# A change to a kernel

A Trainium2 kernel in raw Bass. Each change is traced through the code before it is run; then its result is given, and at the end why.

## The inputs

From the reference program:

~~~python
kernel_name = 'mk_early_fusion_d1_tok_img768_r4_2a2ab4'
~~~

The reference program's inputs, by name, type and shape:

~~~text
x: float32 [32, 3, 96, 96]
txt: float32 [32, 128, 192]
L0_tok_ln1_g: float32 [768]
L0_tok_ln1_b: float32 [768]
L0_tok_W_lin: float32 [768, 192]
L0_tok_b_lin: float32 [192]
L0_tok_ln2_g: float32 [192]
L0_tok_ln2_b: float32 [192]
L0_tok_pos_embedding: float32 [1, 37, 192]
L0_tok_cls_token: float32 [1, 1, 192]
L0_attn_Wq: float32 [192, 192]
L0_attn_bq: float32 [192]
L0_attn_Wk: float32 [192, 192]
L0_attn_bk: float32 [192]
L0_attn_Wv: float32 [192, 192]
L0_attn_bv: float32 [192]
L0_ffn_ln1_g: float32 [192]
L0_ffn_ln1_b: float32 [192]
L0_ffn_in_w: float32 [576, 192]
L0_ffn_in_b: float32 [576]
L0_ffn_out_w: float32 [192, 192]
L0_ffn_out_b: float32 [192]
L0_ffn_mlp_w1: float32 [192, 768]
L0_ffn_mlp_b1: float32 [768]
L0_ffn_mlp_w2: float32 [768, 192]
L0_ffn_mlp_b2: float32 [192]
L0_ffn_ln2_g: float32 [192]
L0_ffn_ln2_b: float32 [192]
L0_ffn_gate_w: float32 [4, 192]
L0_ffn_gate_b: float32 [4]
L0_ffn_exp_w1: float32 [4, 192, 768]
L0_ffn_exp_b1: float32 [4, 768]
L0_ffn_exp_w2: float32 [4, 768, 192]
L0_ffn_exp_b2: float32 [4, 192]
~~~

## The kernel

This version passes the check below. Parts that the changes do not touch are left out, as marked.

~~~python
from contextlib import ExitStack
import numpy as np
import concourse.bass as bass
from concourse import mybir
F32 = mybir.dt.float32
F32R = mybir.dt.float32r
ALU = mybir.AluOpType
ACT = mybir.ActivationFunctionType
AX_X = mybir.AxisListType.X
I32 = mybir.dt.int32
P = 128
B = 32
# ... lines 13 to 15 left out
S = NIMG + NTXT
SE = S + S % 2
D = 192
DA = D + 1
PD = 768
HID = 768
# ... lines 22 to 25 left out
PAIRS = B // 2
KP = PD // P
KH = HID // P
KD = (128, 64)
KA = (128, 65)
EPS = 1e-5
TB = 120
TG = 4
GT = TB * TG
GROUPS = B * S // GT
# ... lines 36 to 43 left out
FULL = (ROWS * TOPK) // GT
HALVES = NE - 1
TILES = FULL + HALVES
# ... lines 47 to 50 left out
BLOCKS = LIST_ROWS // GT
FILL = 3
assert BLOCKS % FILL == 0 and BLOCKS // FILL == PAIRS - 1
FILLED = 16 * (BLOCKS + 1)
# ... lines 55 to 85 left out
        self.sem, self.eng, self.base, self.k = sem, eng, 0, 0
# ... lines 87 to 95 left out
def build_program(nc, a, out):
    ctx = ExitStack()
    def sem(name):
        return ctx.enter_context(nc.semaphore(name))
    def sb(stack, name, shape, dt=F32):
        return stack.enter_context(nc.sbuf_tensor(name, shape, dt))
# ... lines 102 to 106 left out
    PS = ctx.enter_context(nc.psum_tensor("PS", [P, 8, 512], F32))
# ... lines 108 to 111 left out
    b1c = sb(ctx, "b1c", [P, NF, KH])
    g2c = sb(ctx, "g2c", [P, 2])
    b2c = sb(ctx, "b2c", [P, 2])
    gwf = sb(ctx, "gwf", [P, 2, NE])
    gbb = sb(ctx, "gbb", [P, NE])
    token_id = sb(ctx, "token_id", [TB, GROUPS, TG], I32)
    one = ExitStack()
# ... lines 119 to 160 left out
    setup = ExitStack()
# ... lines 162 to 166 left out
    setup.close()
    runs = {}
    for tensor, cols in ((setup_consts, SETUP_COLS), (consts, CONST_COLS)):
        at = 0
# ... lines 171 to 197 left out
    XNTS = (XNT, XNTB)
    sb(one, "gap", [P, 4310 - 2 * PD - KP * P - (1 + PTILES) * D - 9 * PTILES])
    rw1 = sb(one, "rw1", [P, NF, 2, HID])
    rw2 = sb(one, "rw2", [P, NF, KH, D])
    rb2 = sb(one, "rb2", [1, D])
    one.close()
    two = ctx
    w1r = sb(two, "w1r", [P, 3, 4, HID], F32R)
    stage = ExitStack()
    w1s = sb(stage, "w1s", [P, 2, 4, HID], F32R)
    stage.close()
# ... lines 209 to 213 left out
    w2r = sb(two, "w2r", [P, NF, KH, 2 * D], F32R)
    b2r = sb(two, "b2r", [P, D], F32R)
# ... lines 216 to 218 left out
    earlier = sb(two, "earlier", [TB, TB], F32R)
# ... lines 220 to 241 left out
    tile_i = sb(two, "tile_i", [TB, TILES])
    tile_rows = sb(two, "tile_rows", [TB, TILES])
# ... lines 244 to 247 left out
    ntile = sb(two, "ntile", [TB, NE])
    ahead = sb(two, "ahead", [TB, LISTS])
    jump = sb(two, "jump", [TB, LISTS])
    full = sb(two, "full", [TB, NE])
    taken = sb(two, "taken", [TB, NE])
    left = sb(two, "left", [TB, LISTS])
    lists_at = sb(two, "lists_at", [TB, (LATE + HALVES) * LISTS])
    of_list = sb(two, "of_list", [TB, LATE + HALVES, LISTS])
    tile_expert = sb(two, "tile_expert", [TB, TILES])
    tile_start = sb(two, "tile_start", [TB, TILES])
    one_hot = sb(two, "one_hot", [TB, TILES, NE])
    plan = sb(two, "plan", [TB, 2, TILES], I32)
    cs4 = sb(two, "cs4", [TB, TG, NE])
    cs = sb(two, "cs", [TB, TILES, TG])
    ids = sb(two, "ids", [TB, TILES, TG], I32)
# ... lines 263 to 268 stand in the diff
    sb(two, "spare_two", [P, 2 * TG * D - TG * RC - 480 - (3 * NE * NE + 4 * NE + 2 * HALVES + 1 + 2 * (LATE + HALVES) * LISTS
                                                           - NE * NE - TILES * (2 * NE - 1) - 12)])
    X = sb(two, "X", [TB, XBUF, TG, D])
    GF = sb(two, "GF", [P, 3, GT])
    GH0 = sb(two, "GH0", [P, KH, GT], F32R)
    GL0 = sb(two, "GL0", [P, KH, GT], F32R)
    R1 = sb(two, "R1", [TB, TG, RC])
    R2 = sb(two, "R2", [TB, TG, RC])
    R = (R0, R1, R2)
    GH1 = sb(two, "GH1", [P, KH, GT], F32R)
    GL1 = sb(two, "GL1", [P, KH, GT], F32R)
    XT = sb(two, "XT", [P, 2, GT], F32R)
    GH, GL = (GH0, GH1), (GL0, GL1)
    setup_in = sem("setup_in")
    const_in = sem("const_in")
# ... lines 284 to 313 left out
    pool_step = sem("pool_step")
# ... lines 315 to 331 left out
    h1_stored = sem("h1_stored")
# ... lines 333 to 367 left out
    filled = sem("filled")
# ... lines 369 to 371 left out
    actT_ready = sem("actT_ready")
    zfT_ps = sem("zfT_ps")
    zf_ready = sem("zf_ready")
# ... lines 375 to 382 left out
    up_ps = sem("up_ps")
    gelu_ready = sem("gelu_ready")
    high_ready = sem("high_ready")
    hid_ready = sem("hid_ready")
    down_ps = sem("down_ps")
    down_read = sem("down_read")
    var2_ready = sem("var2_ready")
    rstd2_ready = sem("rstd2_ready")
    z2_ready = sem("z2_ready")
    base_stored = [sem(f"base_stored{b}") for b in range(XBUF)]
    plan_ready = sem("plan_ready")
    rows_in = [sem("rows_in0"), sem("rows_in1")]
    w1_stored = sem("w1_stored")
    w1_in = [sem("w1_in0"), sem("w1_in1")]
    meta_ready = sem("meta_ready")
# ... lines 398 to 403 stand in the diff
    def patch_bank(t):
        return 0 if t == 6 else 4
    def token_bank(t):
        return {PTILES - 2: 1, PTILES - 1: 5}.get(t, 2 + t % 2)
    def copies_up_to(g, on_act):
        return sum((k in ON_ACT) == on_act for k in range(g + 1))
    def probT_views(g):
        u, c = g // 3, g % 3
        t, r = TILE_OF[u // 2], u % 2
        src = PS[:, 4 + g % 2, 0:3 * P]
        dst = PT[:, 3 * r + c, :, :]
        if t < 2:
# ... lines 416 to 421 stand in the diff
        return 4 if n < GROUPS - 2 else 7
    def xbuf(i):
        return (i + 1) % 2
    block = ctx.enter_context(nc.Block())
    NVEC = 13
    def bc(ap, n):
        return ap.rearrange("(o d) -> o d", o=1).to_broadcast([n, ap.shape[-1]])
    @block.sync
    def _(sp):
        def load_patches(t):
            if t >= PBUF:
                sp.wait_ge(xnT_ps, t - PBUF + 1)
            sp.dma_start(XPS[t % PBUF][:, :], a["patches"][P * t:P * t + P, :]).then_inc(patches_in[t % PBUF], 16)
        def load_text(i):
            sp.dma_start(H[:, 0:2, :], a["txt"][bass.ds(2 * i, 2)].rearrange("b p d -> p b d")).then_inc(txt_in, 16)
# ... lines 437 to 458 left out
        for k in range(2):
            sp.dma_start(ow[64 * k:P, k, :], a["out_wT"][P * k:P * k + KD[k], :]).then_inc(ow_in, 16)
# ... lines 461 to 468 left out
        def h1_store(i, more):
            sp.wait_ge(h1_ready, i + 1)
            store_tile(i, H1, h1_out, h1_stored)
# ... lines 472 to 485 left out
        def load_raw(f):
            s = raw_in[f]
            w1 = a["mlp_w1"] if f == 0 else a["exp_w1"][f - 1]
            w2 = a["mlp_w2"] if f == 0 else a["exp_w2"][f - 1]
            sp.dma_start(rw1[:, f, 0, :], w1[0:P, :]).then_inc(s, 16)
            for r in range(2):
                sp.dma_start(rw1[64 * r:64 * r + 64, f, 1, :], w1[P:D, :]).then_inc(s, 16)
            sp.dma_start(rw2[:, f, :, :], w2.rearrange("(k p) d -> p k d", p=P)).then_inc(s, 16)
# ... lines 494 to 500 left out
        vec(gwf[:, 0, :], a["gate_wT"][0:P, :])
        for r in range(2):
            vec(gwf[64 * r:64 * r + 64, 1, :], a["gate_wT"][P:D, :])
# ... lines 504 to 510 left out
        def fill(n):
            for k in range(FILL):
                to = listd[bass.ds(n * FILL * GT + k * GT, GT), :].rearrange("(a p) c -> p a c", p=TB)
                sp.dma_start(to, empty[:, :, :]).then_inc(filled, 16)
        sp.wait_ge(empty_ready, 3)
        sp.dma_start(out[ROWS:ROWS + GT, :].rearrange("(a p) d -> p a d", p=TB), empty[:, :, 0:D]).then_inc(filled, 16)
        fill(0)
        fill(PAIRS - 2)
        with sp.Fori(1, PAIRS - 3) as i:
# ... lines 520 to 522 left out
        x1_store(PAIRS - 4)
        h1_store(PAIRS - 2, True)
        fill(PAIRS - 3)
# ... lines 526 to 530 left out
        assert XBUF * GT <= (PAIRS - 3) * 2 * S
        sp.wait_ge(x1_stored, (PAIRS - 3) * 48 + 1)
        for n in range(XBUF):
            load_x(n)
        x1_store(PAIRS - 3)
        h1_store(PAIRS - 1, False)
        x1_store(PAIRS - 2)
        x1_store(PAIRS - 1)
        sp.wait_ge(x1_stored, PAIRS * 48 + 1)
# ... lines 540 to 562 left out
        sp.wait_ge(filled, FILLED)
# ... lines 564 to 568 left out
        for i in range(2, TILES):
# ... lines 570 to 574 left out
            sp.wait_ge(up_ps, (GROUPS + i - 1) * KH)
# ... lines 576 to 579 left out
        for w in range(2):
            sp.wait_ge(added[w], 16 * adds_to(TILES - 1 - (TILES - 1 - w) % 2))
        assert nvec[0] == NVEC, nvec
    @block.gpsimd
    def _(pool):
# ... lines 585 to 610 left out
        nc.gpsimd.memset(eps_half[:, :], -0.5).then_inc(pool_step, 1)
        nc.gpsimd.memset(XA[:, :, D:DA], 1.0).then_inc(pool_step, 1)
        nc.gpsimd.iota(head_at[:, :], [[-HD, 4]], base=64, channel_multiplier=1).then_inc(pool_step, 1)
# ... lines 614 to 617 left out
        nc.gpsimd.memset(PX[:, :, :, S:NTXT + 64], 0.0).then_inc(pool_step, 1)
# ... lines 619 to 625 left out
        last.then_inc(pool_step, 1)
        pool.wait_ge(pool_step, 5)
# ... lines 628 to 688 left out
        rstd(1, 3)
        yrstd(8)
        patch_tokens(8)
        body(0, first=True)
        with pool.Fori(1, PAIRS - 1) as i:
            body(i)
        body(PAIRS - 1, lin=False)
        pool.wait_ge(x1_ready, PAIRS)
        nc.gpsimd.memset(euler[:, :, :], float(np.e)).then_inc(phase_done, 1)
        nc.gpsimd.memset(tri[:, :, :], 1.0).then_inc(pool_step, 1)
        pool.wait_ge(pool_step, 6)
        nc.gpsimd.affine_select(out=tri[:, :, :], in_=tri[:, :, :], compare_op=ALU.is_gt, fill=0.0, base=0,
                                pattern=[[1, LISTS], [-1, LISTS]], channel_multiplier=0).then_inc(pool_step, 1)
        nc.gpsimd.memset(earlier_f[:, :], 1.0).then_inc(pool_step, 1)
        pool.wait_ge(pool_step, 8)
# ... lines 704 to 711 stand in the diff
            nc.gpsimd.memset(expert_no[:, e:e + 1], float(e))
            nc.gpsimd.memset(expert_no[:, NE + e:NE + e + 1], float(NE + e))
        nc.gpsimd.memset(halved[:, :, 0:1], 0.0)
        nc.gpsimd.memset(halved[:, 0, 1:3], -1.0)
        nc.gpsimd.memset(halved[:, 1, 1:2], -float(GT // 2))
        nc.gpsimd.memset(halved[:, 1, 2:3], -float(GT))
        for k in range(TOPK):
            last = nc.gpsimd.memset(nth[:, k:k + 1], float(k))
        nc.gpsimd.iota(plan[:, 0, :], [[1, TILES]], base=0, channel_multiplier=0)
        nc.gpsimd.iota(plan[:, 1, :], [[GT, TILES]], base=0, channel_multiplier=0).then_inc(pool_step, 1)
        def rows_to_out(n):
            nc.gpsimd.dma_start(out[n * GT:n * GT + GT, :].rearrange("(a p) d -> p a d", p=TB), X[:, n % XBUF, :, :],
                                accum_op=ALU.add).then_inc(base_stored[n % XBUF], 16)
        def lexp(n):
            pool.wait_ge(ldiff_ready, n + 1)
# ... lines 727 to 750 left out
        pool.wait_ge(filled, FILLED)
        pool.wait_ge(h1_stored, PAIRS * 48 + 1)
# ... lines 753 to 775 left out
        for i in range(2, TILES):
            add_tile(i, TG * (i - 2))
    @block.scalar
    def _(act):
        def copy(dst, src, scale=1.0):
            return nc.scalar.activation(dst, src, ACT.Copy, scale=scale)
        def scores_of_tokens():
            act.wait_ge(setup_ps, 2)
            copy(AT[:, 0, :], PS[:, 0, 0:DA], float(D) ** -0.5)
            copy(AT[0:65, 1, :], PS[0:65, 0, DA:2 * DA], float(D) ** -0.5).then_inc(setup_act, 1)
        def value_bias_T():
            act.wait_ge(setup_ps, 4)
            copy(vbT[:, 0, :], PS[:, 0, 0:P])
            copy(vbT[:, 1, :], PS[:, 0, P:2 * P]).then_inc(setup_act, 1)
        def transposed(dst, bank, rows, ready):
            copy(dst[:, 0, :, :], PS[:, bank, 0:2 * D].rearrange("p (b c) -> p b c", b=2))
            copy(dst[0:rows, 1, :, :], PS[0:rows, bank + 1, 0:2 * D].rearrange("p (b c) -> p b c", b=2)).then_inc(ready, 1)
        def exps(i, u):
# ... lines 794 to 796 left out
            for c in range(3):
                for r in range(2):
                    to = r * (NTXT + 64)
                    last = nc.scalar.activation(PX[:, u % 2, c, to:to + S], PS[:, 2 * (u % 2) + r, c * S:(c + 1) * S], ACT.Exp,
                                                bias=nb[:, u, 3 * r + c:3 * r + c + 1], scale=-1.0)
            last.then_inc(prob_ready, 1)
        def probsT(i, *gs):
            for g in gs:
                act.wait_ge(probT_ps, i * 18 + g + 1)
                copy(*probT_views(g)).then_inc(probT_act_ready, 1)
        def bias_rows():
            act.wait_ge(setup_first_in, 16)
            copy(lnp_rep[:, :, :], lnp_b[:, :].unsqueeze(2).to_broadcast([P, KP, P]))
            copy(fb_rep[:, 0, :], fb[:, 0:1].to_broadcast([P, P]))
            copy(fb_rep[0:64, 1, :], fb[0:64, 1:2].to_broadcast([64, P])).then_inc(bias_rows_ready, 1)
        def patch_weights(ks):
            act.wait_ge(setup_first_in, 16)
            act.wait_ge(const_first_in, 16)
            for k in ks:
                last = copy(wpatch[:, k, :], wlin[:, k, :], lnp_g[:, k:k + 1])
            last.then_inc(wpatch_ready, 1)
        def weights_high():
            act.wait_ge(setup_in, 16)
            for k in range(2):
                for to, w in ((wqkr, wqk[:, k, :, :]), (wvr, wv[:, k, :])):
                    last = copy(to[:, 2 * k], w, fg[:, k:k + 1])
            last.then_inc(high_weights_ready, 1)
        def centred(t):
            act.wait_ge(mean_ready, t + 1)
            x = XPS[t % PBUF]
            nc.scalar.activation(x[:, :], x[:, :], ACT.Identity, bias=pneg[:, t:t + 1], scale=1.0).then_inc(xn_ready, 1)
        def ynormed(t):
# ... lines 829 to 831 left out
            nc.scalar.activation(YN[:, t % 3, :], YR[:, t % 3, :], ACT.Identity, bias=ynb[:, t:t + 1],
                                 scale=yrs[:, t:t + 1]).then_inc(ynorm_ready, 1)
        def xnT(t):
# ... lines 835 to 837 left out
            to, bank = XNTS[t % 2], patch_bank(t)
            copy(to[:, 0:4, :], PS[:, bank, :].rearrange("p (k c) -> p k c", k=4))
            copy(to[:, 4:6, :], PS[:, bank + 1, 0:2 * P].rearrange("p (k c) -> p k c", k=2)).then_inc(xnT_ready, 1)
# ... lines 841 to 843 left out
        def lin_y(j, m):
            act.wait_ge(lin_y_ps, j * 2 + m + 1)
            copy(YB[0:KA[m], m, :, :], PS[0:KA[m], 6 + m, 0:2 * S].rearrange("p (b q) -> p b q", b=2)).then_inc(lin_y_ready, 1)
        def lin_v(j):
            act.wait_ge(lin_v_ps, j + 1)
            copy(VL[:, 0:2, :], PS[:, 6, 0:2 * D].rearrange("p (b d) -> p b d", b=2))
            copy(VL[:, 2, :], PS[:, 7, 0:D]).then_inc(lin_v_ready, 1)
        def lin_m(j):
            act.wait_ge(lin_m_ps, j * 2 + 1)
            copy(MT[:, :, 0:S], PS[:, 6, 0:2 * S].rearrange("p (b q) -> p b q", b=2))
            act.wait_ge(lin_m_ps, j * 2 + 2)
            for b in range(2):
                own = slice(64 * b, 64 * b + NIMG)
                last = copy(MI[own, b, 0:S], PS[own, 7, 0:S])
            last.then_inc(lin_m_ready, 1)
        def zT(j):
            act.wait_ge(zT_ps, j + 1)
            copy(ZH[:, :], PS[:, 6, 0:2 * D])
            copy(ZS[0:64, :], PS[0:64, 7, 0:2 * D]).then_inc(zT_high, 1)
        def queries(j):
            for v, m in enumerate((0, 0, 2)):
                act.wait_ge(qk_ps, j * 4 + QK_ORDER.index(m) + 1)
                to = Q[:, v, :].rearrange("p (b q) -> p b q", b=2)[:, :, 0:S]
                nc.scalar.activation(to, PS[:, qk_bank(m), 0:2 * SE].rearrange("p (b q) -> p b q", b=2)[:, :, 0:S], ACT.Identity,
                                     bias=qb[:, v:v + 1], scale=own[:, v % 2:v % 2 + 1]).then_inc(q_ready, 1)
        def contextsT(i, b):
            act.wait_ge(ctxT_ps, i * 2 + b + 1)
            src = PS[:, 2 * b, 0:2 * D].rearrange("p (c q) -> p c q", c=2)
            copy(CT[:, 0:2, P * b:P * b + P], src[:, :, 0:P])
            copy(CT[:, 0:2, 2 * P + 64 * b:2 * P + 64 * b + NIMG], src[:, :, P:S]).then_inc(ctxT_ready, 1)
        def w1_high(f):
            if f == 1:
                act.wait_ge(h1_ready, PAIRS)
            if f == 0:
                act.wait_ge(v_ready, PAIRS)
                act.wait_ge(ub_ready, PAIRS)
            act.wait_ge(raw_in[f], 64)
            for k in range(2):
                last = copy(w1_parts(f)[:, 2 * k, :], rw1[:, f, k, :])
            last.then_inc(w1hi_ready, 1)
        def w2_high(f):
            copy(w2r[:, f, :, 0:D], rw2[:, f, :, :]).then_inc(w2hi_ready, 1)
# ... lines 886 to 959 left out
        centred(7)
        xnT(6)
        ynormed(5)
        xnT(7)
        centred(8)
        ynormed(6)
        zT(0)
        xnT(8)
        queries(0)
        ynormed(7)
        ynormed(8)
        body(0)
        with act.Fori(1, PAIRS - 1) as i:
            body(i)
        last_body(PAIRS - 1)
# ... lines 975 to 987 stand in the diff
            act.wait_ge(zfT_ps, n + 1)
            for k in range(2):
                last = scaled(k, ZF[0:KD[k], k, :])
            last.then_inc(zf_ready, 1)
        def row_high(i):
            at, n = xbuf(i), rows_of(i)
            act.wait_ge(actT_ps, GROUPS + i + 1)
            act.wait_ge(actT_ready, GROUPS + i)
            for k, high in ((0, XH[:, at, 0:n]), (1, XS[0:64, at, 0:n])):
# ... lines 997 to 1006 stand in the diff
                act.wait_ge(gelu_ready, n * KH + m + 1 + 2)
                copy(GH[0][:, m, :], GF[:, m % 3, :]).then_inc(high_ready, 1)
        def step(n, at):
            mlp_gelus(n, range(KH))
            if n + 1 < GROUPS:
                token_high(n + 1, 1 - at)
            else:
                row_high(0)
            if n > 0:
                gate_input(n - 1)
            if n == 0:
                w1_high(NF - 1)
                for f in range(1, NF):
                    w2_high(f)
        for n in range(GROUPS):
            step(n, n % 2)
        row_high(1)
        def turn(i):
            base = (GROUPS + i + 1) * KH
            if i == TILES - 2:
                row_high_out(i)
            if i + 1 in (0, EARLY):
                act.wait_ge(plan_ready, 1 if i < 0 else 2)
            e = act.value_load(plan[0:1, 0, i + 1:i + 2], min_val=0, max_val=NE - 1)
            for m in range(KH):
                gelu(base, m, b1c[:, bass.ds(e + 1, 1), m:m + 1].rearrange("p a b -> p (a b)"), rows_of(i + 1))
                if m % 2 == 0:
# ... lines 1034 to 1040 stand in the diff
            if 0 <= i < TILES - 2:
                row_high_out(i)
        def row_high_out(i):
            at, q = i % 2, i // 2
            act.wait_ge(meta_ready, i + 1)
            if q > 0:
                act.wait_ge(added[at], 16 * adds_to(i - 2))
            for t in range(parts_of(i)):
                act.wait_ge(down_ps, GROUPS * TG + parts_to(i) + t + 1)
                nc.scalar.activation(YO[:, at, t, :], PS[0:TB, 4 + t, 0:D], ACT.Copy, scale=cs[:, i, t:t + 1]).then_inc(high_out, 1)
        for i in range(-1, TILES - 1):
            turn(i)
        row_high_out(TILES - 1)
    @block.vector
    def _(dve):
        steps = Steps(dve_step, dve)
        tt, ts, cp = nc.vector.tensor_tensor, nc.vector.tensor_scalar, nc.vector.tensor_copy
        stt = nc.vector.scalar_tensor_tensor
        def own_masks():
            dve.wait_ge(pool_step, 5)
            steps.link(ts(head_at[:, :], head_at[:, :], 31, None, ALU.bitwise_and))
            steps.link(ts(own[:, :], head_at[:, :], HD, None, ALU.is_lt))
        def patch_weights(ks):
            dve.wait_ge(setup_first_in, 16)
            dve.wait_ge(const_first_in, 16)
            for k in ks:
                last = ts(wpatch[:, k, :], wlin[:, k, :], lnp_g[:, k:k + 1], None, ALU.mult)
# ... lines 1068 to 1076 left out
        def pair_biases():
# ... lines 1078 to 1081 left out
            ts(qb[:, 0:2], own[:, 0:2], qkb[:, 0:1], None, ALU.mult)
            ts(qb[:, 2:3], own[:, 0:1], qkb[:, 2:3], None, ALU.mult)
            nc.vector.memset(mx[:, 0, 0:1], 0.0).then_inc(h1_stored, 1)
# ... lines 1085 to 1094 left out
        def stats(j, k, src, n):
# ... lines 1096 to 1101 left out
            ts(ve[:, k - 1, 0:n], mv[:, k - 1, 0:n, 1], EPS, None, ALU.add).then_inc(var_ready[k], 1)
        def normed(j, k, src, dst, n):
            dve.wait_ge(rstd_ready[k], j + 1)
            for t in range(n):
                last = ts(dst(t), src(t), mv[:, k - 1, t, 0:1], rs[:, k - 1, t:t + 1], ALU.subtract, ALU.mult)
            return last
        def patch_stats(t):
# ... lines 1109 to 1113 left out
            ts(pneg[:, t:t + 1], pmv[:, t, 0:1], -1.0, None, ALU.mult).then_inc(mean_ready, 1)
            ts(pve[:, t:t + 1], pmv[:, t, 1:2], EPS, None, ALU.add).then_inc(pvar_ready, 1)
        def token_stats(t):
# ... lines 1117 to 1124 left out
            ts(yneg[:, t:t + 1], ymv[:, t, 0:1], -1.0, None, ALU.mult)
            ts(yve[:, t:t + 1], ymv[:, t, 1:2], EPS, None, ALU.add).then_inc(yvar_ready, 1)
# ... lines 1127 to 1136 left out
        def lin_out(j):
            dve.wait_ge(lin_ps, j + 1)
            dve.wait_ge(h1_stored, j * 48 + 1)
# ... lines 1140 to 1151 left out
            ts(ve[:, 4, :], mv[:, 3, :, 1], 1.0 + EPS, EPS * EPS, ALU.mult, ALU.add).then_inc(var_ready[5], 1)
            ts(ve[:, 3, :], mv[:, 3, :, 1], EPS, None, ALU.add).then_inc(var_ready[4], 1)
# ... lines 1154 to 1161 left out
        def z_out(j):
            dve.wait_ge(rstd_ready[5], j + 1)
            for t in range(3):
                last = ts(Z[:, t, :], H1[:, t, :], mv[:, 3, t, 0:1], rs[:, 4, t:t + 1], ALU.subtract, ALU.mult)
# ... lines 1166 to 1182 left out
        def keys(j, m):
            dve.wait_ge(qk_ps, j * 4 + QK_ORDER.index(m) + 1)
            for at, key, n in ((0, P, NIMG), (NIMG, 0, S)):
                cols = PS[:, qk_bank(m), 0:2 * SE].rearrange("p (b q) -> p b q", b=2)[:, :, key:key + n]
                last = ts(K[:, m // 2, :, at:at + n], cols, qkb[:, m:m + 1], -HEAD_SCALE, ALU.add, ALU.mult)
# ... lines 1188 to 1314 left out
        before = steps.base + steps.k
        N_STEPS = 7
        with dve.Fori(1, PAIRS - 2) as i:
# ... lines 1318 to 1320 left out
        steps.at(before + (PAIRS - 3) * N_STEPS)
        body(PAIRS - 2, more=False)
        last_body(PAIRS - 1)
        x1_out(PAIRS - 1)
        steps.at(steps.base + steps.k)
        def token_low(n, at):
            dve.wait_ge(actT_hi, n + 1)
            tt(XL[:, at, :], PS[:, 0, 0:GT], XH[:, at, :].bitcast(F32), ALU.subtract)
            tt(XS[64:P, at, :], PS[0:64, 1, 0:GT], XS[0:64, at, :].bitcast(F32), ALU.subtract).then_inc(actT_ready, 1)
        nc.vector.memset(mx[:, 0, 0:1], 0.0).then_inc(hid_ready, 3)
        nc.vector.memset(mx[:, 0, 1:2], 0.0).then_inc(gelu_ready, 2)
        nc.vector.memset(mx[:, 0, 2:3], 0.0).then_inc(down_read, 4)
        cp(pad[:, :], ident[:, 0:1]).then_inc(phase_done, 1)
        token_low(0, 0)
        dve.wait_ge(phase_done, 3)
        steps.link(nc.vector.memset(b2r[:, :].bitcast(F32), 0.0))
        dve.wait_ge(vec_in, NVEC * 16)
# ... lines 1338 to 1344 stand in the diff
        def row_low(i):
            at, n = xbuf(i), rows_of(i)
            dve.wait_ge(actT_hi, GROUPS + i + 1)
            tt(XL[:, at, 0:n], ZF[:, 0, 0:n], XH[:, at, 0:n].bitcast(F32), ALU.subtract)
            tt(XS[64:P, at, 0:n], ZF[0:64, 1, 0:n], XS[0:64, at, 0:n].bitcast(F32), ALU.subtract).then_inc(actT_ready, 1)
        def mlp_hidden(n, ms):
            for m in ms:
                dve.wait_ge(high_ready, n * KH + m + 1)
                tt(GL[0][:, m, :], GF[:, m % 3, :], GH[0][:, m, :].bitcast(F32), ALU.subtract).then_inc(hid_ready, 1)
        def row_hidden(i, at, ms):
            base, n = (GROUPS + i) * KH, rows_of(i)
            for m in ms:
                if m % 2 == 0:
                    dve.wait_ge(high_ready, GROUPS * KH + i * (KH // 2) + m // 2 + 1)
                else:
                    dve.wait_ge(gelu_ready, base + m + 1 + 2)
                    steps.link(cp(GH[at][:, m, 0:n], GF[:, m % 3, 0:n]))
                tt(GL[at][:, m, 0:n], GF[:, m % 3, 0:n], GH[at][:, m, 0:n].bitcast(F32), ALU.subtract).then_inc(hid_ready, 1)
        def mlp_sum(n):
            for t in range(TG):
                dve.wait_ge(down_ps, n * TG + t + 1)
            if n == 0:
                dve.wait_ge(x1_stored, PAIRS * 48 + 1)
                dve.wait_ge(h1_stored, PAIRS * 48 + 1)
# ... lines 1369 to 1372 left out
        def mlp_stats(n, ts):
            for t in ts:
                last = nc.vector.bn_stats(st2[:, t, :], X[:, n % XBUF, t, :])
            steps.link(last)
        def mlp_moments():
# ... lines 1378 to 1381 left out
            ts(ve2[:, :], mv2[:, :, 1], EPS, None, ALU.add).then_inc(var2_ready, 1)
        def x2_normed(n):
# ... lines 1384 to 1387 left out
            for t in range(TG):
                last = ts(to[:, t, 0:D], X[:, n % XBUF, t, :], mv2[:, t, 0:1], rs2[:, t:t + 1], ALU.subtract, ALU.mult)
            last.then_inc(z2_ready, 1)
            cp(to[:, :, D + NE].bitcast(I32), token_id[:, n, :])
        def routing(n):
# ... lines 1393 to 1405 left out
            ts(sel[:, :], rank[:, :, :].rearrange("p t e -> p (t e)"), float(TOPK), None, ALU.is_lt).then_inc(sel_ready, 1)
# ... lines 1407 to 1449 left out
        def start_of_tile(lo, n, lists, to):
# ... lines 1451 to 1456 left out
            steps.link(ts(plan[:, 1, lo:lo + n], tile_start[:, 0:n], float(LIST_ROWS - GT), None, ALU.min))
        def plan_early():
# ... lines 1459 to 1461 left out
            steps.link(ts(taken[:, :], ahead[:, 0:NE], -1.0, None, ALU.mult))
            steps.link(ts(taken[:, :], taken[:, :], float(EARLY), 0.0, ALU.add, ALU.max))
# ... lines 1464 to 1468 left out
        def plan_late_counts():
            length_of_lists()
            tiles_of_lists(ntile, ALU.is_gt, 0)
            steps.link(ts(jump[:, 0:NE], jump[:, 0:NE], float(GT // 2), None, ALU.subtract))
# ... lines 1473 to 1476 left out
        def plan_late_slots():
# ... lines 1478 to 1481 left out
            steps.link(ts(split[:, :], ahead[:, NE:NE + 1], -float(LATE), 0.0, ALU.add, ALU.max))
# ... lines 1483 to 1485 left out
        def plan_late_tiles():
            n = LATE + HALVES
            start_of_tile(EARLY, n, LISTS, of_list[:, :, :])
            tt(one_hot[:, EARLY:TILES, :], of_list[:, :, 0:NE], of_list[:, :, NE:LISTS], ALU.add)
            steps.link(ts(tile_start[:, 0:n], tile_expert[:, 0:n], float(NE), -float(NE), ALU.is_ge, ALU.mult))
            tt(plan[:, 0, EARLY:TILES], tile_expert[:, 0:n], tile_start[:, 0:n], ALU.add).then_inc(plan_ready, 1)
# ... lines 1492 to 1535 left out
        def rows_next(i):
            if i < TILES:
                row_low(i)
                row_meta(i, i % 2, i // 2)
        def turn_before_first():
# ... lines 1541 to 1543 left out
            rows_next(1)
# ... lines 1545 to 1548 left out
        def turn(i):
            if i == TILES - 2:
                row_out(i, (0, 1))
            if i + 1 < TILES:
                row_hidden(i + 1, (i + 1) % 2, HALF[0])
# ... lines 1554 to 1557 left out
                row_hidden(i + 1, (i + 1) % 2, HALF[1])
            if i == FULL:
                rows_next(i + 2)
            if i != TILES - 2:
                row_out(i, (0, 1))
            if i < FULL:
                rows_next(i + 2)
# ... lines 1565 to 1581 left out
        for i in range(1, TILES):
            turn(i)
    @block.tensor
    def _(pe):
        def mm(o, l, r, start=True, stop=True):
            return nc.tensor.matmul(o, l, r, start=start, stop=stop)
        def tr(o, x, rows=P):
            return nc.tensor.transpose(o, x, ident[0:rows, 0:rows])
        def keep_running(bank, n, at=0):
            for _ in range(n):
                tr(PS[:, bank, at:at + P], ident[:, :])
        pe.wait_ge(ident_ready, 2)
        def scores_of_tokens():
            pe.wait_ge(setup_in, 16)
            for m in range(2):
                for k in range(2):
                    last = mm(PS[0:KA[m], 0, m * DA:(m + 1) * DA], wqa[0:KD[k], k, P * m:P * m + KA[m]], wka[0:KD[k], k, :], k == 0, k == 1)
            last.then_inc(setup_ps, 1)
        def patch_bias():
            pe.wait_ge(const_first_in, 16)
            pe.wait_ge(bias_rows_ready, 1)
            for k in range(KP):
                last = mm(PS[:, 1, 0:D], lnp_rep[:, k, :], wlin[:, k, :], k == 0, k == KP - 1)
            last.then_inc(setup_ps, 1)
        def biases():
            pe.wait_ge(lin_bias_ready, 1)
            for m in range(4):
                for k in range(2):
                    mm(PS[:, 1, 2 * D + m:2 * D + m + 1], wqk[0:KD[k], k, m, :], fb[0:KD[k], k:k + 1], k == 0, k == 1)
            for k in range(2):
                last = mm(PS[:, 1, D:2 * D], fb_rep[0:KD[k], k, :], wv[0:KD[k], k, :], k == 0, k == 1)
# ... lines 1613 to 1617 left out
        def output_bias():
            pe.wait_ge(setup_act, 2)
            pe.wait_ge(ow_in, 32)
            for k in range(2):
                last = mm(PS[:, 0, 2 * P:2 * P + D], vbT[:, k, :], ow[:, k, :], k == 0, k == 1)
            last.then_inc(setup_ps, 1)
        def transpose_set(x, bank, rows, ps):
            for k in range(2):
                w = rows[k]
                o = PS[0:w, bank + k, 0:2 * D].rearrange("p (b c) -> p b c", b=2)
# ... lines 1628 to 1631 left out
        def scores(i, s):
# ... lines 1633 to 1635 left out
            for c in range(3):
# ... lines 1637 to 1639 left out
                for g in range(4):
                    rows = slice(32 * g, 32 * g + 32)
                    q, k = Q[rows, c, :], K[rows, c // 2, :, (1 - g % 2) * NIMG:(1 - g % 2) * NIMG + S]
                    if t < 2:
                        last = mm(PS[:, g, c * S:c * S + S], q[:, D * t:D * t + P], k[:, t, :])
                    else:
                        for b in range(2):
                            last = mm(PS[64 * b:64 * b + 64, g, c * S:c * S + S], q[:, D * b + P:D * b + D], k[:, b, :])
# ... lines 1648 to 1664 left out
        def patches_T(t):
# ... lines 1666 to 1668 left out
            elif t > 0:
# ... lines 1670 to 1673 left out
        def patch_tokens(t):
# ... lines 1675 to 1680 left out
            for k in range(KP):
                last = mm(o, XNTS[t % 2][:, k, :], wpatch[:, k, :], k == 0, k == KP - 1)
# ... lines 1683 to 1688 left out
        def lin_y(j, core):
            pe.wait_ge(xaT_ready, j + 1)
            for m in range(2):
                for k in range(2):
                    last = mm(PS[0:KA[m], 6 + m, 0:2 * S].rearrange("p (b q) -> p b q", b=2), AT[0:KA[k], k, P * m:P * m + KA[m]],
                              XAT[0:KA[k], k, :, 0:S], k == 0, k == 1)
                last.then_inc(lin_y_ps, 1)
        def lin_v(j, part):
            pe.wait_ge(lin_y_ready, j * 2 + part + 1)
            if part == 0:
                for b in range(2):
                    for k in range(2):
                        mm(PS[:, 6, b * D:(b + 1) * D], XAT[0:KA[k], k, b, 0:P], wva[0:KA[k], k, :], k == 0, k == 1)
            else:
                for k in range(2):
                    for b in range(2):
                        last = mm(PS[64 * b:64 * b + 64, 7, 0:D], XAT[0:KA[k], k, b, P:D], wva[0:KA[k], k, :], k == 0, k == 1)
                last.then_inc(lin_v_ps, 1)
        def lin_m(j):
            pe.wait_ge(lin_v_ready, j + 1)
            for b in range(2):
                for k in range(2):
                    last = mm(PS[:, 6, b * S:(b + 1) * S], XAT[0:KA[k], k, b, 0:P], YB[0:KA[k], k, b, :], k == 0, k == 1)
            last.then_inc(lin_m_ps, 1)
            for k in range(2):
                for b in range(2):
                    last = mm(PS[64 * b:64 * b + 64, 7, 0:S], XAT[0:KA[k], k, b, P:D], YB[0:KA[k], k, b, :], k == 0, k == 1)
            last.then_inc(lin_m_ps, 1)
        def lin_tokens(j, b):
# ... lines 1718 to 1720 left out
            mm(o, MT[:, b, q], VL[:, b, :], True, False)
            mm(o, MI[:, b, q], VL[:, 2, :], False, True)
            if b == 1:
                q = slice(P, D)
                image_out = [PS[64 * c:64 * c + 64, 6 + c, D:2 * D] for c in range(2)]
                for c in range(2):
                    mm(image_out[c], MT[:, c, q], VL[:, c, :], True, False)
                for c in range(2):
                    last = mm(image_out[c], MI[:, c, q], VL[:, 2, :], False, True)
                last.then_inc(lin_ps, 1)
        def z_T(j):
            pe.wait_ge(z_ready, j + 1)
            transpose_set(Z, 6, KD, zT_ps)
        def split_product(o, ws, cols, weights_stay):
            zh, zl, zs = (cols(t) for t in (ZH, ZL, ZS))
            parts = ((ws[:, 0], zh), (ws[:, 1], zh), (ws[:, 0], zl), (ws[:, 2], zs), (ws[:, 3], zs))
            for n, (w, z) in enumerate(parts):
                last = mm(o, *((w, z) if weights_stay else (z, w)), n == 0, n == 4)
            return last
        def queries_keys(j, ms):
            for m in ms:
# ... lines 1742 to 1754 left out
        def contexts_T(i, b):
# ... lines 1756 to 1760 left out
            for c in range(3):
# ... lines 1762 to 1764 left out
                bank, col = (2 * b, c * D) if c < 2 else (1, b * D)
                for k in range(2):
                    for j in range(4):
                        half, r = j // 2, j % 2
                        last = mm(PS[32 * j:32 * j + 32, bank, col:col + S], VX[:, k, b, 4 * c + j, :],
# ... lines 1770 to 1784 left out
        def project(i):
            pe.wait_ge(cnT_ready, i + 1)
            for t in range(3):
                o = PS[:, 4, t * D:(t + 1) * D] if t < 2 else PS[:, 5, 0:D]
                for k in range(2):
                    last = mm(o, CNT[:, k, P * t:P * t + P], ow[:, k, :], k == 0, k == 1)
# ... lines 1791 to 1916 left out
        pe.wait_ge(qk_zeroed, 1)
        queries_keys(0, QK_ORDER)
        patch_tokens(8)
        body(0, first=True)
        with pe.Fori(1, PAIRS - 1) as i:
            body(i)
        last_body(PAIRS - 1)
        def transpose_group(x, ps, parts=TG):
            for t in range(parts):
                for k in range(2):
                    last = tr(PS[0:KD[k], k, TB * t:TB * t + TB], x[:, t, P * k:P * k + KD[k]], TB)
            last.then_inc(ps, 1)
        def tokens_in(n):
            pe.wait_ge(x_in[n % XBUF], 16 * (n // XBUF) + 16)
            transpose_group(X[:, n % XBUF, :, :], actT_ps)
# ... lines 1932 to 1966 stand in the diff
                pe.wait_ge(down_read, s * TG + 3 + 1)
                if n > 0:
# ... lines 1969 to 1975 stand in the diff
            o, w = PS[0:TB, prefix_bank(n), PREFIX_AT:PREFIX_AT + TG * NE], TG * NE
            if d == 0:
                pe.wait_ge(sel_ready, n + 1)
                pe.wait_ge(down_read, s * TG + 3 + 1)
                if n > 0:
                    pe.wait_ge(prefix_read_done, n)
                mm(o, earlier[:, :], sel[:, :], True, False)
            else:
                mm(o[:, NE * d:w], ones[0:TB, :], sel[:, 0:w - NE * d], False, d == TG - 1)
            if d == TG - 1:
                o = PS[0:TB, prefix_bank(n), PREFIX_AT + w:PREFIX_AT + w + NE]
                for t in range(TG):
                    last = mm(o, ones[0:TB, :], sel[:, NE * t:NE * t + NE], t == 0, t == TG - 1)
                last.then_inc(prefix_ps, 1)
        mlp_w1 = lambda part, m: w1r[:, 0, part, P * m:P * m + P]
        mlp_w2 = lambda k, n: w2r[:, 0, k, 0:n]
# ... lines 1992 to 2015 stand in the diff
                for t in range(TG):
                    gate(n - 1, n, t)
                rows_T(1)
            down(n, GH[0], GL[0], mlp_w2, b2r[:, :], (3,), n - 2 if n > 1 else None)
        tokens_in(0)
        keep_running(6, 8)
        pe.wait_ge(phase_done, 3)
        pe.wait_ge(w1lo_ready, W1_ORDER.index(0) + 1)
        for n in range(GROUPS):
            step(n, n % 2)
        def second(i):
            at, last = i % 2, GROUPS - 1
            if i == EARLY:
                pe.wait_ge(plan_ready, 2)
            if i == 0:
                pe.wait_ge(plan_ready, 1)
# ... lines 2032 to 2047 stand in the diff
                down(GROUPS + i, GH[at], GL[at], w2, None, (2,), last - 2 + i if i in (1, 2) else None)
            if i == 3:
                pe.wait_ge(prefix_read_done, GROUPS)
            if i < FULL:
                down(GROUPS + i, GH[at], GL[at], w2, None, (3,))
        def turn(i):
            at, last = i % 2, GROUPS - 1
            if i == TILES - 2:
                second(i)
            if i + 1 < TILES:
# ... lines 2058 to 2067 stand in the diff
            turn(i)
    ctx.close()
_RENAMED = {
    "txt": "txt", "lnp_g": "L0_tok_ln1_g", "lnp_b": "L0_tok_ln1_b", "W_lin": "L0_tok_W_lin", "b_lin": "L0_tok_b_lin",
    "ln2_g": "L0_tok_ln2_g", "ln2_b": "L0_tok_ln2_b", "pos": "L0_tok_pos_embedding", "cls": "L0_tok_cls_token",
    "Wq": "L0_attn_Wq", "bq": "L0_attn_bq", "Wk": "L0_attn_Wk", "bk": "L0_attn_bk", "bv": "L0_attn_bv",
    "f1_g": "L0_ffn_ln1_g", "f1_b": "L0_ffn_ln1_b", "in_b": "L0_ffn_in_b", "out_b": "L0_ffn_out_b",
    "mlp_w1": "L0_ffn_mlp_w1", "mlp_b1": "L0_ffn_mlp_b1", "mlp_w2": "L0_ffn_mlp_w2", "mlp_b2": "L0_ffn_mlp_b2",
    "f2_g": "L0_ffn_ln2_g", "f2_b": "L0_ffn_ln2_b", "gate_b": "L0_ffn_gate_b",
    "exp_w1": "L0_ffn_exp_w1", "exp_b1": "L0_ffn_exp_b1", "exp_w2": "L0_ffn_exp_w2", "exp_b2": "L0_ffn_exp_b2",
}
_TRANSPOSED = {"WvT": "L0_attn_Wv", "in_wT": "L0_ffn_in_w", "out_wT": "L0_ffn_out_w", "gate_wT": "L0_ffn_gate_w"}
def attention_constants(np_, v):
    f = np_.zeros
    c = {name: f((128,) + shape, np_.float32) for name, shape in SETUP_COLS + CONST_COLS}
    c["wlin"][:] = v["W_lin"].reshape(KP, 128, D).transpose(1, 0, 2)
# ... lines 2084 to 2089 left out
    for k in range(2):
        rows, n = slice(128 * k, 128 * k + KD[k]), KD[k]
        for name, w, bias in (("wqa", "Wq", "bq"), ("wka", "Wk", "bk")):
            c[name][0:n, k, 0:D], c[name][0:n, k, D] = v[w][rows], v[bias][rows]
        c["wva"][0:n, k] = v["WvT"][rows]
        for at in range(0, 128, n):
# ... lines 2096 to 2136 left out
~~~

## The check

Each version is built for the chip and then run in the instruction-level simulator with its race detector on. The run must end, and the outputs must be finite and agree with the reference within bounds. A version can fail by a data race, a semaphore race, a deadlock, NaN or inf, wrong values, a read of memory that it has not written, or a refusal by the build. The simulator fills memory that was never written with NaN and refuses most reads of bytes that still belong to an earlier tile.

## Change 1, to the kernel above

~~~diff
--- before.py
+++ after.py
@@ -263,6 +263,10 @@
     XH = sb(two, "XH", [P, 2, GT], F32R)
     XL = sb(two, "XL", [P, 2, GT], F32R)
     XS = sb(two, "XS", [P, 2, GT], F32R)
+    stage = ExitStack()
+    sb(stage, "first_of_ZF", [P, GT])
+    XTP = sb(stage, "XTP", [P, GT], F32R)
+    stage.close()
     ZF = sb(two, "ZF", [P, 2, GT])
     earlier_f = ZF[0:TB, 0, 0:TB]
     R0 = sb(two, "R0", [TB, TG, RC])
@@ -398,6 +402,7 @@
     b2_in = [sem(f"b2_in{b}") for b in range(4)]
     high_out = sem("high_out")
     y_ready = sem("y_ready")
+    xt_ready = sem("xt_ready")
     added = [sem("added0"), sem("added1")]
     def qk_bank(m):
         return (2, 7, 6, 3)[m]
@@ -416,6 +421,7 @@
             return dst[:, :, D * t:D * t + P], src.rearrange("p (h q) -> p h q", h=3)
         return dst.rearrange("p h (b q) -> p h b q", b=2)[:, :, :, P:D], src.rearrange("p (h b q) -> p h b q", h=3, b=2)
     HALF = (range(KH // 2), range(KH // 2, KH))
+    UP_BANK = (2, 3, 0, 1, 2, 3)
     GATE_AT = 2 * D
     PREFIX_AT = GATE_AT + TG * NE
     def prefix_bank(n):
@@ -704,8 +710,6 @@
         nc.gpsimd.affine_select(out=earlier_f[:, :], in_=earlier_f[:, :], compare_op=ALU.is_gt, fill=0.0, base=0,
                                 pattern=[[1, TB]], channel_multiplier=-1).then_inc(pool_step, 1)
         pool.wait_ge(pool_step, 9)
-        nc.gpsimd.memset(ZF[64:P, 1, :], 0.0).then_inc(pool_step, 1)
-        pool.wait_ge(pool_step, 10)
         for e in range(NE):
             nc.gpsimd.memset(region[:, e:e + 1], float(e * REGION))
             nc.gpsimd.memset(carry[:, e:e + 1], float(e * REGION))
@@ -975,13 +979,15 @@
         def token_high(n, at):
             act.wait_ge(actT_ps, n + 1)
             copy(XH[:, at, :], PS[:, 0, 0:GT])
+            copy(XTP[64:P, :], PS[0:64, 1, 0:GT]).then_inc(xt_ready, 1)
             copy(XS[0:64, at, :], PS[0:64, 1, 0:GT]).then_inc(actT_hi, 1)
+        act.wait_ge(filled, FILLED)
+        act.wait_ge(h1_stored, PAIRS * 48 + 1)
         token_high(0, 0)
         act.wait_ge(x1_ready, PAIRS)
         nc.scalar.activation(ones[:, :], ident[:, 0:TB], ACT.Copy, scale=0.0, bias=1.0).then_inc(phase_done, 1)
         act.wait_ge(phase_done, 3)
         w2_high(0)
-        act.wait_ge(filled, FILLED)
         def scaled(k, to, n=GT):
             return nc.scalar.activation(to, PS[0:KD[k], k, 0:n], ACT.Identity, bias=b2c[0:KD[k], k:k + 1], scale=g2c[0:KD[k], k:k + 1])
         def gate_input(n):
@@ -997,10 +1003,11 @@
                 scaled(k, ZF[0:KD[k], k, 0:n], n)
                 last = scaled(k, high, n)
             last.then_inc(actT_hi, 1)
+            scaled(1, XT[64:P, at, 0:n], n).then_inc(xt_ready, 1)
         def gelu(base, m, bias, n=GT):
             act.wait_ge(up_ps, base + m + 1)
             act.wait_ge(hid_ready, base + m + 1)
-            nc.scalar.activation(GF[:, m % 3, 0:n], PS[:, 2 + m % 2, 0:n], ACT.Gelu, bias=bias, scale=1.0).then_inc(gelu_ready, 1)
+            nc.scalar.activation(GF[:, m % 3, 0:n], PS[:, UP_BANK[m], 0:n], ACT.Gelu, bias=bias, scale=1.0).then_inc(gelu_ready, 1)
         def mlp_gelus(n, ms):
             for m in ms:
                 gelu(n * KH, m, b1c[:, 0, m:m + 1])
@@ -1034,7 +1041,7 @@
                     n = rows_of(i + 1)
                     act.wait_ge(gelu_ready, base + m + 1 + 2)
                     copy(GH[(i + 1) % 2][:, m, 0:n], GF[:, m % 3, 0:n]).then_inc(high_ready, 1)
-                if m == KH // 2 - 1 and i == 1:
+                if m == KH - 1 and i == 1:
                     gate_input(GROUPS - 1)
             if i >= 0 and i + 2 < TILES:
                 row_high(i + 2)
@@ -1338,7 +1345,7 @@
         steps.link(cp(b2r[0:1, :], rb2[:, :]))
         tt(b2r[32:33, :], rb2[:, :], b2r[0:1, :].bitcast(F32), ALU.subtract)
         w2_low(0)
-        dve.wait_ge(pool_step, 11)
+        dve.wait_ge(pool_step, 10)
         cp(earlier[:, :], earlier_f[:, :])
         cp(tile_i[:, :], plan[:, 0, :])
         cp(tile_rows[:, :], plan[:, 1, :])
@@ -1932,35 +1939,52 @@
         def rows_T(i):
             pe.wait_ge(rows_in[i % 2], 16 * (i // 2) + 16)
             transpose_group(RT[:, i % 2, :, :], actT_ps, parts_of(i))
-        def up(s, at, w, ms, gate_of=None):
+        def up(s, at, w, gate_of=None):
             n = rows_of(s - GROUPS)
-            xh, xl, xs = XH[:, at, 0:n], XL[:, at, 0:n], XS[:, at, 0:n]
-            for m in ms:
-                o = PS[:, 2 + m % 2, 0:n]
-                pe.wait_ge(gelu_ready, s * KH + m + 1)
-                mm(o, w(0, m), xh, True, False)
-                mm(o, w(0, m), xl, False, False)
-                mm(o, w(1, m), xh, False, False)
-                mm(o, w(2, m), xs, False, False)
-                mm(o, w(3, m), xs, False, True).then_inc(up_ps, 1)
-                if gate_of is not None and m >= KH - TG:
-                    gate(gate_of, s, m - KH + TG)
-        def down(s, gh, gl, w, bias, ts, prefix_of=None, gate_of=None):
-            for t in ts:
-                bank = PS[0:TB, 4 + t, :]
+            xh, xl, xs = (x[:, at, 0:n] for x in (XH, XL, XS))
+            xt = XT[:, at, 0:n] if s >= GROUPS else XTP
+            for pair in range(0, KH, 2):
+                for m in (pair, pair + 1):
+                    o = PS[:, UP_BANK[m], 0:n]
+                    if m < 2:
+                        pe.wait_ge(gelu_ready, s * KH + m + 1)
+                    elif m > 3:
+                        pe.wait_ge(gelu_ready, s * KH + m - 1)
+                    elif s == GROUPS:
+                        pe.wait_ge(xt_ready, GROUPS + 2)
+                    elif s < GROUPS and s > 1:
+                        pe.wait_ge(zf_ready, s - 1)
+                    mm(o, w(0, m), xh, True, False)
+                    mm(o, w(0, m), xl, False, False)
+                    mm(o, w(1, m), xh, False, False)
+                    mm(o, w(2, m), xs, False, False)
+                pe.wait_ge(xt_ready, s + 1)
+                mm(PS[:, UP_BANK[pair], 0:n], w(3, pair)[0:64], xs[0:64], False, True).then_inc(up_ps, 1)
+                mm(PS[:, UP_BANK[pair + 1], 0:n], w(3, pair + 1)[64:P], xt[64:P], False, True).then_inc(up_ps, 1)
+                if gate_of is not None and pair > 0:
+                    for t in (pair - 2, pair - 1):
+                        gate(gate_of, s, t)
+        def down_product(s, gh, gl, w, bias, t, k):
+            bank = PS[0:TB, 4 + t, :]
+            if k == 0:
                 pe.wait_ge(down_read, (GROUPS + 1) * TG + parts_to(s - GROUPS - 1) + t + 1)
-                for k in range(KH):
-                    if t == 0:
-                        pe.wait_ge(hid_ready, s * KH + k + 1 + 3)
-                    mm(bank[:, 0:2 * D], gh[:, k, TB * t:TB * t + TB], w(k, 2 * D), k == 0, False)
-                    last = mm(bank[:, 0:D], gl[:, k, TB * t:TB * t + TB], w(k, D), False, bias is None and k == KH - 1)
-                    if prefix_of is not None and k < TG:
-                        prefix(prefix_of, s, k)
-                    if gate_of is not None and k < TG:
-                        gate(gate_of, s, k)
+            if t == 0:
+                pe.wait_ge(hid_ready, s * KH + k + 1 + 3)
+            mm(bank[:, 0:2 * D], gh[:, k, TB * t:TB * t + TB], w(k, 2 * D), k == 0, False)
+            last = mm(bank[:, 0:D], gl[:, k, TB * t:TB * t + TB], w(k, D), False, bias is None and k == KH - 1)
+            if k == KH - 1:
                 if bias is not None:
                     last = mm(bank[:, 0:D], ones[:, :], bias, False, True)
                 last.then_inc(down_ps, 1)
+        def down(s, gh, gl, w, bias, ts, prefix_of=None, rows_next=None):
+            for t in ts:
+                for k in range(KH):
+                    down_product(s, gh, gl, w, bias, t, k)
+                    if prefix_of is not None and k < TG:
+                        prefix(prefix_of, s, k)
+                    if rows_next is not None and t == 0 and k == 2:
+                        pe.wait_ge(gelu_ready, (s + 1) * KH + 4 + 2)
+                        rows_T(rows_next)
         def gate(n, s, t):
             if t == 0:
                 pe.wait_ge(zf_ready, n + 1)
@@ -1969,7 +1993,7 @@
                     pe.wait_ge(ldiff_ready, n)
             o = PS[0:TB, 7, GATE_AT + NE * t:GATE_AT + NE * t + NE]
             for k in range(2):
-                last = mm(o, ZF[:, k, TB * t:TB * t + TB], gwf[:, k, :], k == 0, k == 1)
+                last = mm(o, ZF[0:KD[k], k, TB * t:TB * t + TB], gwf[0:KD[k], k, :], k == 0, k == 1)
             if t == TG - 1:
                 last.then_inc(gate_ps, 1)
         def prefix(n, s, d):
@@ -1992,24 +2016,28 @@
         def gated_T(n):
             pe.wait_ge(z2_ready, n + 1)
             pe.wait_ge(actT_ready, n + 3 if n + 1 < GROUPS else n + 4)
+            pe.wait_ge(xt_ready, n + 3 if n + 1 < GROUPS else n + 4)
             transpose_group(R[n % RBUF], zfT_ps)
         def step(n, at):
             later = n > 0
             pe.wait_ge(actT_ready, n + 1)
-            up(n, at, mlp_w1, range(KH), n - 2 if n > 1 else None)
+            up(n, at, mlp_w1, n - 2 if n > 1 else None)
             if n == 0:
                 pe.wait_ge(w2lo_ready, 1)
-                pe.wait_ge(pool_step, 11)
-            if n + 1 < GROUPS:
-                tokens_in(n + 1)
-            else:
-                rows_T(0)
+                pe.wait_ge(pool_step, 10)
             if n > 2:
                 pe.wait_ge(prefix_read_done, n - 2)
-            down(n, GH[0], GL[0], mlp_w2, b2r[:, :], (0, 1))
+            for k in range(KH):
+                for t in range(TG - 1):
+                    down_product(n, GH[0], GL[0], mlp_w2, b2r[:, :], t, k)
+                if k == 2:
+                    pe.wait_ge(gelu_ready, n * KH + 4 + 2)
+                    if n + 1 < GROUPS:
+                        tokens_in(n + 1)
+                    else:
+                        rows_T(0)
             if later:
                 gated_T(n - 1)
-            down(n, GH[0], GL[0], mlp_w2, b2r[:, :], (2,))
             if n > 1:
                 pe.wait_ge(ldiff_ready, n - 1)
             if n == GROUPS - 1:
@@ -2032,16 +2060,17 @@
                 pe.wait_ge(w2lo_ready, NF)
             e = pe.value_load(plan[0:1, 0, i:i + 1], min_val=0, max_val=NE - 1)
             w2 = lambda k, n: w2r[:, bass.ds(e + 1, 1), k, 0:n].rearrange("p o c -> p (o c)")
-            if i < TILES - 2 and i != 1:
-                rows_T(i + 2)
+            rows_next = i + 2 if i < TILES - 2 else None
             if i == 0:
                 pe.wait_ge(prefix_read_done, GROUPS - 2)
             if i == 1:
-                down(GROUPS + i, GH[at], GL[at], w2, None, (0,), None, last)
-                rows_T(i + 2)
+                down(GROUPS + i, GH[at], GL[at], w2, None, (0,))
+                for t in range(TG):
+                    gate(last, GROUPS + i, t)
+                rows_T(rows_next)
                 down(GROUPS + i, GH[at], GL[at], w2, None, (1,))
             else:
-                down(GROUPS + i, GH[at], GL[at], w2, None, (0, 1))
+                down(GROUPS + i, GH[at], GL[at], w2, None, (0, 1), None, rows_next)
             if i == 2:
                 pe.wait_ge(ldiff_ready, GROUPS)
             if i < FULL:
@@ -2058,10 +2087,10 @@
                 w1 = lambda part, m: w1r[:, 2 - at, part, P * m:P * m + P]
                 pe.wait_ge(w1_in[1 - at], 16 * ((i + 1) // 2) + 16)
                 pe.wait_ge(actT_ready, GROUPS + i + 2)
-                up(GROUPS + i + 1, xbuf(i + 1), w1, HALF[0])
+                up(GROUPS + i + 1, xbuf(i + 1), w1)
                 if i == 1:
+                    pe.wait_ge(gelu_ready, (GROUPS + i + 1) * KH + 4 + 2)
                     gated_T(last)
-                up(GROUPS + i + 1, xbuf(i + 1), w1, HALF[1])
             if i >= 0 and i != TILES - 2:
                 second(i)
         for i in range(-1, TILES):
~~~

### Trace

1. The hunks in order.
- `XTP` is [P, GT] F32R and overlays `ZF[:, 1, :]`; `first_of_ZF` covers `ZF[:, 0, :]`.
- New semaphore `xt_ready`.
- `UP_BANK = (2, 3, 0, 1, 2, 3)`.
- Pool loses the memset of `ZF[64:P, 1, :]` and one `pool_step` increment.
- ACT: `token_high` also writes `XTP[64:P]`, and the `filled` and `h1_stored` waits precede its first call. `row_high` also writes `XT[64:P, at]`. Gelus read `UP_BANK`. `gate_input(GROUPS - 1)` moves to `m == KH - 1`.
- DVE waits `pool_step` 10.
- PE: `up` goes pairwise, with its last products halved over K. `down` is split into `down_product`, the transposes move inside it, and gates slice by `KD`. `gated_T` gains an `xt_ready` wait.

2. `pool_step`: 5 at setup, then tri 6, its select 7, `earlier_f` 8, its select 9, the plan iota 10. Both printed waits of 11 became 10, so no printed waiter is left short.

3. Is `ZF[64:P, 1]` still read without its zeros? Gates now use `ZF[0:KD[k], k]` with `gwf[0:KD[k], k]`, which is 64 rows at k = 1. `scaled(k, ZF[0:KD[k], ...])` and `row_low` stop at partition 63 there as well. `XTP` uses partitions 64 to 127 only, so the two names never share a live byte.

4. Values: `w(3)` times `xs` over 128 rows becomes 64 rows against the high part. Even m uses `xs[0:64]`; odd m uses `w(3)[64:P]` against `xt[64:P]`, a copy of the same high values. `load_raw` fills both 64-row halves with the same weights. The builder of the low part is left out. The dropped low-times-low term is tiny. The two half products go to different banks (2/3, 0/1, 2/3), so these adjacent row tiles do not share a bank, which is the combination the Trainium skill's PSUM page forbids.

5. `XTP` has one buffer; can `token_high(n + 1)` overwrite it under `up(n)`? It waits `actT_ps` n + 2, raised by `tokens_in(n + 1)`, now at k == 2 of the down loop, behind all of `up(n)`. Matmuls complete in program order by the TensorE page. PE reads `XTP` after `xt_ready` s + 1. `XT[:, at]` of `row_high(i)` was last read by `up(GROUPS + i - 2)`, and `rows_T(i)` follows that. NIMG is 37 from nine patch tiles, S is 165 and GROUPS is 11, so step 10 uses at 0 and `xbuf(0)` is 1.

6. Banks 2 and 3. `gelu_ready` starts at 2. At s = 1, m = 0 waits 7, five gelus done, so m = 4 of step 0 has left bank 2. m = 1 waits 8, six done. m = 4 waits s*KH + 3, meaning gelu 0 of this step, whose `up_ps` was raised after pair 0. m = 5 waits for gelu 1. There is no cycle here.

7. Banks 0 and 1 in the MLP, s = 5. Earlier readers of the transposes there are the three token copies, `token_low(5)` and `gate_input(3)`. `actT_ready` 6 covers the first four, since the `XTP` copy precedes the `XS` copy that raises `actT_hi`. `zf_ready` 4 covers `gate_input(3)`. At s = 0 and 1 no gate input precedes. At s = GROUPS, `xt_ready` 13 covers `row_high(1)`, and `gate_input(9)` comes before it on ACT.

8. Row tiles: `row_high` reads bank 1 once more after raising `actT_hi`. Does `up(13)` at m = 3 overwrite bank 1 under that read? It has no wait of its own there, but pair 0 ends with `pe.wait_ge(xt_ready, s + 1)`, value 14, which is `row_high(2)`. That stands before m = 2, so the read is ordered. The same holds on the last tile.

9. Transposes into banks 0 and 1: `tokens_in(n + 1)` waits `gelu_ready` n*KH + 6, four gelus of this step, so m = 2 and 3 are read. `rows_T` inside `down` waits (s + 1)*KH + 6, the same for the tile whose `up` has just run. `gated_T` waits `actT_ready` and `xt_ready`: n + 3 normally, GROUPS + 3 for the last, so all readers of the previous transposes are done. In `second(1)` the gates wait `zf_ready` 11 before `rows_T(3)`.

10. Cycles. Gelu m = 3 needs hidden 0 (offset 3), and gelu m = 5 needs hidden 2, which is in `HALF[0]`. `gate_input(10)` after m = 5 needs `gated_T(10)`, which needs gelu 3 of tile 2 and `row_high(2)`, both earlier on ACT. The routing behind `gate_ps` can wait after `HALF[0]` without blocking these. The k == 2 position needs three hidden chunks of the current product and old `down_read` and `prefix_read_done` values. Gates moved later in `up`, which loosens them.

11. Down interleave: t = 0, 1, 2 accumulate in banks 4, 5 and 6, one group per bank, each started at k == 0. `down_ps` rises in t order at k = 5. The `prefix_read_done` wait stands before bank 4 is restarted.

12. First write of `XTP` at the phase change. `token_high(0, 0)` follows `filled`, full `h1_stored` and `actT_ps` 1. SP issues all fills and `h1_store(15)` with no printed dependence on that ACT copy, so no cycle shows. `actT_ps` puts PE's first phase behind it. It does not wait `x1_ready` 16, so DVE's `x1_out(15)` can still run. Whether that touches bytes under `ZF[64:P, 1]` depends on a layout left out. The printed lines show no such overlap, and the added waits name the DMAs reading the fill source and H1.

13. Gate operands are F32, with K = 64 at k = 1; the new ACT copies move 64 partitions from 0 to 64, as DVE already does for `XS`. `XT` was already allocated, and `XTP` takes no new space.

14. Weighing: no certain fault was found. The riskiest new access in the steady loops is the extra bank 1 read in `row_high`, closed by `xt_ready` s + 1 after pair 0. The remaining doubt is the early `XTP` write against `x1_out(15)`, which would show as a race. The forecast is a pass.

Verdict before the run: it passes the check (chance of passing: 73 in 100).

### Result

The version passed the check.

## Why change 1 passed

A near version failed with a data race:

~~~text
PsumBankConflict: PSUM bank conflict (core 0): PE WRITE(PS) and the earlier Activation READ(PS) both use PSUM bank 1, partitions 0-31, and nothing orders them: the earlier instruction is Activation instruction #1260 and engine PE is only synchronized with Activation instructions through #1259.
Prior Instruction I-3295 : ACT Activation out=[dt.float32r@XT_set+61920:[[960, 64], [1, 480]]] in=[dt.float32@PS_set+512:[[4096, 64], [1, 480]], dt.float32@b2c_set+1:[[2, 64], [1, 1]], dt.float32@g2c_set+1:[[2, 64], [1, 1]], 0] func=ActivationFunctionType.Identity  update:S[xt_ready]++1
[cut]
~~~

From that version to this one:

~~~diff
--- before.py
+++ after.py
@@ -1952,5 +1952,4 @@
                         pe.wait_ge(gelu_ready, s * KH + m - 1)
                     elif s == GROUPS:
-                        pe.wait_ge(actT_ready, GROUPS + 2)
                         pe.wait_ge(xt_ready, GROUPS + 2)
                     elif s < GROUPS and s > 1:
@@ -2018,4 +2017,5 @@
             pe.wait_ge(z2_ready, n + 1)
             pe.wait_ge(actT_ready, n + 3 if n + 1 < GROUPS else n + 4)
+            pe.wait_ge(xt_ready, n + 3 if n + 1 < GROUPS else n + 4)
             transpose_group(R[n % RBUF], zfT_ps)
         def step(n, at):
~~~

The easiest place to break was bank 1 under `row_high`. That helper raises `actT_hi`, then reads `PS[0:64, 1, ...]` once more in `scaled(1, XT[64:P, at, 0:n], n).then_inc(xt_ready, 1)`. `actT_ready`, derived from `actT_hi`, therefore does not show that this read has finished.

In the last MLP step, n = 10, PE transposes `rows_T(0)` and then calls `gated_T(9)`, which writes banks 0 and 1 again. Its `actT_ready` wait is 12, reached through the `actT_hi` of `row_high(0)` and `row_low(0)`. Now `xt_ready` 12 also holds PE until that final read completes.

The near version lacked this wait. Its message names PE's write of bank 1 and the ACT read of I-3295, synchronized one instruction short (#1259 against #1260). The output offset 61920 = 64·960 + 480 means partition 64, `at` = 1, which fits `row_high` of an even tile. The message does not name the PE instruction, but the only wait added between the versions is in `gated_T`. `gated_T(10)` already followed `up(13)` and its wait for `xt_ready` 14, so the pair is `gated_T(9)` and `row_high(0)`.

The other differing line, `actT_ready` `GROUPS + 2`, was removed and `xt_ready` `GROUPS + 2` remained. The earlier wait 12 in `turn` covers the operands `XH`, `XL` and `XS`, and `xt_ready` 12 covers `XT`. The rule, from the PSUM page and the message: two engines on one bank and quadrant need an order.

On a chip. No chip run of this version is shown, and a pass in the simulator leaves that open.

The trace in hindsight. The forecast was right. Step 9 decided it: `gated_T` waits on both `actT_ready` and `xt_ready`, which is exactly the line missing from the near version. Step 8 recognised the late bank 1 read but applied it to `up(13)`, and step 14 named only that closure; the near run points to `gated_T(9)` instead. Steps 4, 5 and 12 rest partly on left-out lines (the low weight parts, the shapes, and the bytes `x1_out(15)` touches). The pass settles, for the simulator, the open doubt of step 12 about the early `XTP` write, and the values doubt of step 4 within the check's bounds.

To carry over. When a change adds a PSUM read after the increment that used to mark the last read, recheck every later writer of that bank, transposes included, and every later reader of it on another engine, for a wait that covers the new read.
